# Re-tiling the score and attention-product steps from 800 to 1024 columns (seven steps over two full PSUM banks each), with theta and output projections kept on 800-column strips

A Trainium2 kernel in raw Bass, reviewed for correctness before it was run.

## The reference

~~~python
import numpy as np
import jax
import jax.numpy as jnp
def _softmax(x, axis=-1):
    return jax.nn.softmax(x, axis=axis)
def _gelu(x):
    return jax.nn.gelu(x, approximate=True)
def _silu(x):
    return jax.nn.silu(x)
def _sigmoid(x):
    return jax.nn.sigmoid(x)
def _layernorm(x, axis=-1, eps=1e-5):
    m = jnp.mean(x, axis=axis, keepdims=True)
    v = jnp.var(x, axis=axis, keepdims=True)
    return (x - m) / jnp.sqrt(v + eps)
def _scatter_add(tgt, idx, src, axis=0):
    return tgt.at[idx].add(src)
def _segment_sum(src, seg, n):
    return jax.ops.segment_sum(src, seg, n)
kernel_name = 'mk_conv_seq_d1_conv_nchw256_7085b4'
def setup_inputs(seed: int = 0):
    np.random.seed(seed)
    _w = jnp.asarray
    def _rec_inputs():
        import jax
        import jax.numpy as jnp
        _gk = jax.random.key(seed)
        x = -0.0006128 + 1 * jax.random.normal(jax.random.fold_in(_gk, 1), (2, 256, 80, 80), jnp.float32)
        return x
    x = _rec_inputs()
    def _L0_conv_setup():
        import jax, jax.numpy as jnp
        import numpy as np
        CHANNEL = 256
        REDUCTION = 2
        CI = CHANNEL // REDUCTION
        B, H, W = (2, 80, 80)
        def _proj(x, w, b):
            return jnp.einsum('bchw,oc->bohw', x, w) + b[None, :, None, None]
        key = jax.random.key(seed)
        ks = jax.random.split(key, 9)
        s = 0.05
        return {'x': jax.random.normal(ks[0], (B, CHANNEL, H, W), jnp.float32), 'g_w': jax.random.normal(ks[1], (CI, CHANNEL), jnp.float32) * s, 'g_b': jax.random.normal(ks[2], (CI,), jnp.float32) * s, 'theta_w': jax.random.normal(ks[3], (CI, CHANNEL), jnp.float32) * s, 'theta_b': jax.random.normal(ks[4], (CI,), jnp.float32) * s, 'phi_w': jax.random.normal(ks[5], (CI, CHANNEL), jnp.float32) * s, 'phi_b': jax.random.normal(ks[6], (CI,), jnp.float32) * s, 'W_w': jax.random.normal(ks[7], (CHANNEL, CI), jnp.float32) * s, 'W_b': jax.random.normal(ks[8], (CHANNEL,), jnp.float32) * s}
    _L0_conv_all = _L0_conv_setup()
    _L0_conv_in = {k: v for k, v in _L0_conv_all.items() if k in ('g_w', 'g_b', 'theta_w', 'theta_b', 'phi_w', 'phi_b', 'W_w', 'W_b', )}
    del _L0_conv_all
    return {
        "x": x,
        "L0_conv_g_w": _L0_conv_in["g_w"],
        "L0_conv_g_b": _L0_conv_in["g_b"],
        "L0_conv_theta_w": _L0_conv_in["theta_w"],
        "L0_conv_theta_b": _L0_conv_in["theta_b"],
        "L0_conv_phi_w": _L0_conv_in["phi_w"],
        "L0_conv_phi_b": _L0_conv_in["phi_b"],
        "L0_conv_W_w": _L0_conv_in["W_w"],
        "L0_conv_W_b": _L0_conv_in["W_b"],
    }
def reference(x, L0_conv_g_w, L0_conv_g_b, L0_conv_theta_w, L0_conv_theta_b, L0_conv_phi_w, L0_conv_phi_b, L0_conv_W_w, L0_conv_W_b):
    import jax
    import jax.numpy as jnp
    def _L0_conv_ref(x, g_w, g_b, theta_w, theta_b, phi_w, phi_b, W_w, W_b):
        import jax, jax.numpy as jnp
        import numpy as np
        CHANNEL = 256
        REDUCTION = 2
        CI = CHANNEL // REDUCTION
        B, H, W = (2, 80, 80)
        def _proj(x, w, b):
            return jnp.einsum('bchw,oc->bohw', x, w) + b[None, :, None, None]
        b, c, h, w = x.shape
        n = h * w
        g_x = _proj(x, g_w, g_b).reshape(b, CI, n).transpose(0, 2, 1)
        theta_x = _proj(x, theta_w, theta_b).reshape(b, CI, n).transpose(0, 2, 1)
        phi_x = _proj(x, phi_w, phi_b).reshape(b, CI, n)
        f = jnp.einsum('bnc,bcm->bnm', theta_x, phi_x)
        f_div_C = jax.nn.softmax(f, axis=1)
        y = jnp.einsum('bnm,bmc->bnc', f_div_C, g_x)
        y = y.transpose(0, 2, 1).reshape(b, CI, h, w)
        W_y = _proj(y, W_w, W_b)
        return W_y + x
    def _gn(v, G=32, eps=1e-5):
        B_, C_, H_, W_ = v.shape
        g = v.reshape(B_, G, C_ // G, H_, W_)
        m = jnp.mean(g, axis=(2, 3, 4), keepdims=True)
        s = jnp.var(g, axis=(2, 3, 4), keepdims=True)
        return ((g - m) / jnp.sqrt(s + eps)).reshape(v.shape)
    def _ln_c(v, eps=1e-6):
        m = jnp.mean(v, axis=1, keepdims=True)
        s = jnp.var(v, axis=1, keepdims=True)
        return (v - m) / jnp.sqrt(s + eps)
    def _ln_t(v, eps=1e-5):
        m = jnp.mean(v, axis=-1, keepdims=True)
        s = jnp.var(v, axis=-1, keepdims=True)
        return (v - m) / jnp.sqrt(s + eps)
    def _to_tokens(v):
        B_, C_, H_, W_ = v.shape
        return v.reshape(B_, C_, H_ * W_).transpose(0, 2, 1)
    def _from_tokens(t, like):
        B_, C_, H_, W_ = like.shape
        return t.transpose(0, 2, 1).reshape(B_, C_, H_, W_)
    x = _L0_conv_ref(x, L0_conv_g_w, L0_conv_g_b, L0_conv_theta_w, L0_conv_theta_b, L0_conv_phi_w, L0_conv_phi_b, L0_conv_W_w, L0_conv_W_b)
    return x
_drawn_inputs = setup_inputs
def setup_inputs(seed=0):
    import zlib
    import numpy as np
    out = dict(_drawn_inputs(seed))
    spreads = {}
    factors = {}
    for name, (base, spread) in spreads.items():
        noise = np.random.default_rng([zlib.crc32(name.encode()), seed]).standard_normal(out[name].shape)
        drawn = base * np.exp(spread * noise) if base else spread * noise
        out[name] = jnp.asarray(drawn.astype(out[name].dtype))
    for name, factor in factors.items():
        out[name] = (out[name] * factor).astype(out[name].dtype)
    return out
~~~

## The kernel before

This version passed the check below.

~~~python
import concourse.bass as bass
from concourse import mybir
from contextlib import ExitStack
def build_non_local_block(nc, x, g_wT, g_b, theta_wT, theta_b, phi_wT, phi_b, out_wT, out_b, out):
    f32, f32r = mybir.dt.float32, mybir.dt.float32r
    ACT, ALU, AX = mybir.ActivationFunctionType, mybir.AluOpType, mybir.AxisListType
    B, C, H, W = x.shape
    N = H * W
    P = 128
    CI = theta_wT.shape[1]
    assert CI == P
    KC = C // P
    HB = C // P
    TILES = N // P
    BANK = 512
    HALF = 400
    STEP = 2 * HALF
    STEPS = N // STEP
    CHUNK = 2 * STEP
    CHUNKS = N // CHUNK
    PROJ_AT = 5
    RECIP_AT = 4
    STAGES = 6
    BLOCKS = N // HALF
    USES = STEPS + 1
    xf = x.rearrange("b (k p) h w -> b p k (h w)", p=P)
    outf = out.rearrange("b (k p) h w -> b p k (h w)", p=P)
    ctx = ExitStack()
    with ctx:
        def sb(name, shape, dt=f32):
            return ctx.enter_context(nc.sbuf_tensor(name, shape, dt))
        def sem(name):
            return ctx.enter_context(nc.semaphore(name))
        w_theta = sb("w_theta", [P, KC, CI])
        w_phi = sb("w_phi", [P, KC, CI])
        w_g = sb("w_g", [P, KC, CI])
        w_out = sb("w_out", [CI, C])
        bias_theta = sb("bias_theta", [P, 1])
        bias_phi = sb("bias_phi", [P, 1])
        bias_out = sb("bias_out", [P, HB])
        bias_g = sb("bias_g", [P, CI])
        theta_hi = sb("theta_hi", [CI, N], f32r)
        theta_lo = sb("theta_lo", [CI, N], f32r)
        y_sum = sb("y_sum", [CI, N])
        scores = [sb(f"scores{i}", [P, N]) for i in range(2)]
        probs_hi = sb("probs_hi", [P, N], f32r)
        probs_lo = sb("probs_lo", [P, N], f32r)
        stage = sb("stage", [P, STAGES, KC, HALF])
        x_tile = [sb(f"x_tile{i}", [P, KC, P]) for i in range(2)]
        phi_full = sb("phi_full", [CI, P])
        phi_hi = [sb(f"phi_hi{i}", [CI, P], f32r) for i in range(2)]
        phi_lo = [sb(f"phi_lo{i}", [CI, P], f32r) for i in range(2)]
        g_full = [sb(f"g_full{i}", [P, CI]) for i in range(2)]
        g_scaled = sb("g_scaled", [P, CI])
        g_hi = [sb(f"g_hi{i}", [P, CI], f32r) for i in range(2)]
        g_lo = [sb(f"g_lo{i}", [P, CI], f32r) for i in range(2)]
        step_max = [sb(f"step_max{i}", [P, STEPS]) for i in range(2)]
        neg_max = [sb(f"neg_max{i}", [P, 1]) for i in range(2)]
        row_sum = [sb(f"row_sum{i}", [P, 1]) for i in range(2)]
        inv_sum = [sb(f"inv_sum{i}", [P, 1]) for i in range(2)]
        pair = [ctx.enter_context(nc.psum_tensor(f"pair{i}", [P, 2, BANK], f32)) for i in range(2)]
        y_pair = [ctx.enter_context(nc.psum_tensor(f"y_pair{i}", [P, 2, BANK], f32)) for i in range(2)]
        theta_weights_in = sem("theta_weights_in")
        weights_in = sem("weights_in")
        x_tile_in = [sem(f"x_tile_in{i}") for i in range(2)]
        stage_in = [sem(f"stage_in{i}") for i in range(STAGES)]
        stage_out = [sem(f"stage_out{i}") for i in range(STAGES)]
        spare_in = [sem(f"spare_in{i}") for i in range(CHUNKS)]
        spare_out = sem("spare_out")
        pair_filled = sem("pair_filled")
        pair_drained = sem("pair_drained")
        theta_hi_ready = sem("theta_hi_ready")
        phi_hi_ready = sem("phi_hi_ready")
        phi_ready = sem("phi_ready")
        max_ready = sem("max_ready")
        exp_done = sem("exp_done")
        inv_ready = sem("inv_ready")
        g_hi_ready = sem("g_hi_ready")
        g_ready = sem("g_ready")
        hi_ready = sem("hi_ready")
        lo_ready = sem("lo_ready")
        y_filled = sem("y_filled")
        y_added = sem("y_added")
        tail_lo_ready = sem("tail_lo_ready")
        LAST = B * TILES - 1
        assert STEPS % 2 == 0 and HB * STEPS % 2 == 0 and TILES % 2 == 0
        FIRST_PROJ = 4
        THETA_WEIGHTS, WEIGHTS = 2, 6
        def output_in(T):
            known = isinstance(T, int) and T > TILES and T <= LAST
            return T // TILES - 1 if known and T % TILES == 2 else None
        def runs(T):
            if not isinstance(T, int):
                return True, True, True, True
            return T <= LAST, 1 <= T <= LAST + 1, T >= 2, T < LAST
        def is_last(T):
            return isinstance(T, int) and T == LAST + 2
        BY_VECTOR = [(LAST - 1, CHUNKS - 1), (LAST, 0)]
        def by_pool(U, k):
            return not isinstance(U, int) or (U, k) not in BY_VECTOR
        def lo_count(U, k):
            before = sum(c <= (U, k) for c in BY_VECTOR) if isinstance(U, int) else 0
            return U * CHUNKS + k + 1 - before
        def since(T, first):
            return not isinstance(T, int) or T >= first
        def extra(T):
            return sum(STEPS * (T >= b * TILES) + HB * STEPS * (T > b * TILES + 2) for b in range(1, B))
        def period_base(T, e):
            return STEPS + 1 + USES * T + e
        def theta_base(b):
            return period_base(b * TILES, extra(b * TILES - 1)) if b else 0
        def theta_use(b, j):
            return theta_base(b) + j + (b == 0 and j >= FIRST_PROJ)
        def outputs_ahead(T, j):
            return 0 if output_in(T) is None else HB * j
        def projection(T, e):
            return period_base(T - 1, e) + PROJ_AT + outputs_ahead(T - 1, PROJ_AT)
        def use(T, j, e):
            late = j >= PROJ_AT and runs(T)[3]
            return period_base(T, e) + j + late + outputs_ahead(T, j + 1)
        def output_use(b, j, o):
            T = (b + 1) * TILES + 2
            if b < B - 1:
                return use(T, j, extra(T)) - HB + o
            return period_base(LAST + 1, extra(LAST)) - 1 + HB * j + o
        def buffer(par, idx):
            return (STEPS + 1 + par * USES + idx) % 2
        def step_buffer(T, par, j):
            return buffer(par, j + (j >= PROJ_AT and runs(T)[3]))
        def schedule(period, theta, Fori):
            for b in range(B):
                theta(b)
                first = b * TILES
                for T in range(first, first + 4):
                    period(T, T % 2, extra(T))
                with Fori(first + 4, first + TILES - 2 * (b == B - 1), 2) as T:
                    period(T, 0, extra(first + 4))
                    period(T + 1, 1, extra(first + 4))
            for T in range(LAST - 1, LAST + 3):
                period(T, T % 2, extra(LAST))
        def banks(ap, j):
            return ap[:, j * STEP:(j + 1) * STEP].rearrange("p (h c) -> p h c", h=2)
        def chunk(ap, k):
            return ap[:, k * CHUNK:(k + 1) * CHUNK]
        def theta_stage(b, i):
            return BLOCKS * b + i
        def output_stage(b, i):
            return BLOCKS * (2 + b) + i - 2 * SPARES * (b == B - 1 and i >= STAGES + 2 * SPARES)
        SPARES = CHUNKS
        spare = [chunk(scores[(LAST - 1) % 2], k).rearrange("p (k c) -> p k c", k=KC) for k in range(SPARES)]
        def spare_of(b, j):
            n = j - STAGES // 2
            return n if b == B - 1 and 0 <= n < SPARES else None
        assert B == 2 and BLOCKS % 2 == 0 and STAGES % 2 == 0
        block = ctx.enter_context(nc.Block())
        @block.sync
        def _(sp):
            def load_tile(b, t, par):
                T = b * TILES + t
                if since(T, 2):
                    sp.wait_ge(phi_ready, T - 1)
                sp.dma_start(x_tile[par][:, :, :], xf[b, :, :, bass.ds(t * P, P)]).then_inc(x_tile_in[par], 16)
            def load_stage(b, i, u):
                s = u % STAGES
                sp.dma_start(stage[:, s, :, :], xf[b, :, :, i * HALF:(i + 1) * HALF]).then_inc(stage_in[s], 16)
            def load_theta(b, i):
                u = theta_stage(b, i)
                if u >= STAGES:
                    n = u - STAGES
                    sp.wait_ge(pair_filled, theta_use(n // BLOCKS, n % BLOCKS // 2) + 1)
                load_stage(b, i, u)
            def stores_before(u):
                return 16 * sum(v % STAGES == u % STAGES for v in range(output_stage(0, 0), u))
            def load_residual(b, i):
                u = output_stage(b, i)
                if stores_before(u):
                    sp.wait_ge(stage_out[u % STAGES], stores_before(u))
                else:
                    sp.wait_ge(pair_filled, theta_use(B - 1, (BLOCKS + i - STAGES) // 2) + 1)
                load_stage(b, i, u)
            def load_spares():
                for n in range(SPARES):
                    k, j = n, n + STAGES // 2
                    if by_pool(LAST - 1, k):
                        sp.wait_ge(lo_ready, lo_count(LAST - 1, k))
                    else:
                        sp.wait_ge(tail_lo_ready, 1)
                    sp.dma_start(spare[n][:, :, :], xf[B - 1, :, :, j * STEP:(j + 1) * STEP]
                                 ).then_inc(spare_in[n], 16)
            def output(b):
                for i in range(BLOCKS):
                    if i % 2 == 0:
                        sp.wait_ge(pair_drained, output_use(b, i // 2, HB - 1) + 1)
                    n = spare_of(b, i // 2)
                    if n is None:
                        s = output_stage(b, i) % STAGES
                        sp.dma_start(outf[b, :, :, i * HALF:(i + 1) * HALF], stage[:, s, :, :]
                                     ).then_inc(stage_out[s], 16)
                    elif i % 2 == 0:
                        sp.dma_start(outf[b, :, :, i * HALF:i * HALF + STEP], spare[n][:, :, :]
                                     ).then_inc(spare_out, 16)
                    if b < B - 1 and i >= 1 and i - 1 + STAGES < BLOCKS:
                        load_residual(b, i - 1 + STAGES)
                    if b == B - 1 and STAGES <= i < STAGES + 2:
                        load_residual(b, i + 2 * SPARES)
            load_theta(0, 0)
            load_theta(0, 1)
            load_tile(0, 0, 0)
            load_tile(0, 1, 1)
            for i in range(2, BLOCKS):
                load_theta(0, i)
            for i in range(STAGES):
                load_theta(1, i)
            load_tile(0, 2, 0)
            load_tile(0, 3, 1)
            with sp.Fori(4, TILES - 1, 2) as t:
                load_tile(0, t, 0)
                load_tile(0, t + 1, 1)
            for t in range(3):
                load_tile(1, t, t % 2)
            for i in range(STAGES, BLOCKS):
                load_theta(1, i)
            for i in range(STAGES):
                load_residual(0, i)
            for t in (3, 4):
                load_tile(1, t, t % 2)
            output(0)
            load_tile(1, 5, 1)
            with sp.Fori(6, TILES - 1, 2) as t:
                load_tile(1, t, 0)
                load_tile(1, t + 1, 1)
            for i in range(STAGES):
                load_residual(1, i)
            load_spares()
            output(1)
            sp.wait_ge(spare_out, 16 * SPARES)
            for s in range(STAGES):
                u = output_stage(B - 1, BLOCKS) + (s - output_stage(B - 1, BLOCKS)) % STAGES
                sp.wait_ge(stage_out[s], stores_before(u))
        @block.tensor
        def _(pe):
            def await_pair(n):
                if since(n, 2):
                    pe.wait_ge(pair_drained, n - 1)
            def product(into, parts, at):
                for i, (stationary, moving) in enumerate(parts):
                    for h in range(2):
                        last = nc.tensor.matmul(into[:, h, 0:HALF], stationary[:, :],
                                                moving[:, at + h * HALF:at + (h + 1) * HALF],
                                                start=i == 0, stop=i == len(parts) - 1)
                return last
            def project(T, par, n, buf):
                await_pair(n)
                pe.wait_ge(x_tile_in[par], (T - par) * 8 + 16)
                for k in range(KC):
                    nc.tensor.matmul(pair[buf][:, 0, 0:P], w_phi[:, k, :], x_tile[par][:, k, :],
                                     start=k == 0, stop=k == KC - 1)
                for k in range(KC):
                    last = nc.tensor.matmul(pair[buf][:, 1, 0:CI], x_tile[par][:, k, :], w_g[:, k, :],
                                            start=k == 0, stop=k == KC - 1)
                last.then_inc(pair_filled, 1)
            def output_step(b, j):
                for o in range(HB):
                    n = output_use(b, j, o)
                    await_pair(n)
                    for h in range(2):
                        at = j * STEP + h * HALF
                        last = nc.tensor.matmul(pair[n % 2][:, h, 0:HALF], w_out[:, o * P:(o + 1) * P],
                                                y_sum[:, at:at + HALF], start=True, stop=True)
                    last.then_inc(pair_filled, 1)
            def last_output_step(j):
                pe.wait_ge(y_added, LAST * STEPS + j + 1)
                output_step(B - 1, j)
            def period(T, par, e):
                own, _, products, proj = runs(T)
                for j in range(STEPS):
                    if j == PROJ_AT and proj:
                        project(T + 1, 1 - par, projection(T + 1, e), buffer(par, PROJ_AT))
                    if output_in(T) is not None:
                        pe.wait_ge(y_added, (T - 3) * STEPS + j + 1)
                        output_step(output_in(T), j)
                    if own:
                        await_pair(use(T, j, e))
                        if j == 0:
                            pe.wait_ge(phi_ready, T + 1)
                        if isinstance(T, int) and T % TILES == 0:
                            pe.wait_ge(pair_drained, theta_use(T // TILES, j) + 1)
                        parts = ((phi_lo[par], theta_hi), (phi_hi[par], theta_lo), (phi_hi[par], theta_hi))
                        product(pair[step_buffer(T, par, j)], parts, j * STEP).then_inc(pair_filled, 1)
                    if products:
                        if j == 0:
                            pe.wait_ge(g_ready, T - 1)
                        if j % 2 == 0 and not by_pool(T - 2, j // 2):
                            pe.wait_ge(tail_lo_ready, BY_VECTOR.index((T - 2, j // 2)) + 1)
                        elif j % 2 == 0:
                            pe.wait_ge(lo_ready, lo_count(T - 2, j // 2))
                        if since(T, 3) or j >= 2:
                            pe.wait_ge(y_added, (T - 2) * STEPS + j - 1)
                        parts = ((g_lo[par], probs_hi), (g_hi[par], probs_lo), (g_hi[par], probs_hi))
                        product(y_pair[j % 2], parts, j * STEP).then_inc(y_filled, 1)
                    if is_last(T) and j:
                        last_output_step(j - 1)
                if is_last(T):
                    last_output_step(STEPS - 1)
            def theta(b):
                if b == 0:
                    pe.wait_ge(theta_weights_in, 16 * THETA_WEIGHTS)
                for j in range(STEPS):
                    if b == 0 and j == FIRST_PROJ:
                        pe.wait_ge(weights_in, 16 * WEIGHTS)
                        project(0, 0, FIRST_PROJ, FIRST_PROJ % 2)
                    n = theta_use(b, j)
                    await_pair(n)
                    for h in range(2):
                        u = theta_stage(b, 2 * j + h)
                        pe.wait_ge(stage_in[u % STAGES], 16 * (u // STAGES + 1))
                        for k in range(KC):
                            last = nc.tensor.matmul(pair[n % 2][:, h, 0:HALF], w_theta[:, k, :],
                                                    stage[:, u % STAGES, k, :],
                                                    start=k == 0, stop=k == KC - 1)
                    last.then_inc(pair_filled, 1)
            schedule(period, theta, pe.Fori)
        @block.scalar
        def _(act):
            def load_weight(dst, src):
                return act.dma_start(dst[:, :, :], src.rearrange("(k p) c -> p k c", p=P))
            load_weight(w_theta, theta_wT).then_inc(theta_weights_in, 16)
            act.dma_start(bias_theta[:, :], theta_b.rearrange("(p a) -> p a", a=1)).then_inc(theta_weights_in, 16)
            load_weight(w_phi, phi_wT).then_inc(weights_in, 16)
            load_weight(w_g, g_wT).then_inc(weights_in, 16)
            act.dma_start(bias_phi[:, :], phi_b.rearrange("(p a) -> p a", a=1)).then_inc(weights_in, 16)
            act.dma_start(bias_g[:, :], g_b.partition_broadcast(P)).then_inc(weights_in, 16)
            act.dma_start(w_out[:, :], out_wT).then_inc(weights_in, 16)
            act.dma_start(bias_out[:, :], out_b).then_inc(weights_in, 16)
            def round_hi(U, q, k):
                act.wait_ge(exp_done, U + 1)
                if since(U, 1):
                    act.wait_ge(y_filled, (U - 1) * STEPS + 2 * k + 2)
                nc.scalar.activation(chunk(probs_hi, k), chunk(scores[q], k), ACT.Copy).then_inc(hi_ready, 1)
            def round_phi(T, par, n):
                act.wait_ge(pair_drained, n + 1)
                nc.scalar.activation(phi_hi[par][:, :], phi_full[:, :], ACT.Copy).then_inc(phi_hi_ready, 1)
            def scale_g(U, q):
                act.wait_ge(inv_ready, U + 1)
                if since(U, 1):
                    act.wait_ge(g_ready, U)
                nc.scalar.activation(g_scaled[:, :], g_full[q][:, :], ACT.Copy, scale=inv_sum[q][:, :])
                if since(U, 2):
                    act.wait_ge(y_filled, (U - 1) * STEPS)
                nc.scalar.activation(g_hi[q][:, :], g_full[q][:, :], ACT.Copy,
                                     scale=inv_sum[q][:, :]).then_inc(g_hi_ready, 1)
            def period(T, par, e):
                _, softmax, _, proj = runs(T)
                U, q = T - 1, 1 - par
                if softmax:
                    act.wait_ge(max_ready, U + 1)
                    nc.scalar.activation(scores[q][:, :], scores[q][:, :], ACT.Exp, bias=neg_max[q][:, :],
                                         accum_out=row_sum[q][:, :]).then_inc(exp_done, 1)
                    round_hi(U, q, 0)
                    scale_g(U, q)
                    round_hi(U, q, 1)
                if proj:
                    round_phi(T + 1, 1 - par, projection(T + 1, e))
                if softmax:
                    round_hi(U, q, 2)
                    round_hi(U, q, 3)
            def theta(b):
                if b == 0:
                    act.wait_ge(theta_weights_in, 16 * THETA_WEIGHTS)
                for j in range(STEPS):
                    if b == 0 and j == FIRST_PROJ + 1:
                        round_phi(0, 0, FIRST_PROJ)
                    n = theta_use(b, j)
                    act.wait_ge(pair_filled, n + 1)
                    nc.scalar.activation(banks(theta_hi, j), pair[n % 2][:, :, 0:HALF], ACT.Identity,
                                         bias=bias_theta[:, :]).then_inc(theta_hi_ready, 1)
            schedule(period, theta, act.Fori)
        @block.gpsimd
        def _(pool):
            def lo_part(U, q, k):
                pool.wait_ge(hi_ready, U * CHUNKS + k + 1)
                nc.gpsimd.tensor_tensor(chunk(probs_lo, k), chunk(scores[q], k),
                                        chunk(probs_hi, k).bitcast(f32), ALU.subtract).then_inc(lo_ready, 1)
            def phi_part(T, par):
                pool.wait_ge(phi_hi_ready, T + 1)
                nc.gpsimd.tensor_tensor(phi_lo[par][:, :], phi_full[:, :], phi_hi[par][:, :].bitcast(f32),
                                        ALU.subtract).then_inc(phi_ready, 1)
            def period(T, par, e):
                _, softmax, _, proj = runs(T)
                U, q = T - 1, 1 - par
                if softmax and by_pool(U, 0):
                    lo_part(U, q, 0)
                if softmax:
                    pool.wait_ge(g_hi_ready, U + 1)
                    nc.gpsimd.tensor_tensor(g_lo[q][:, :], g_scaled[:, :], g_hi[q][:, :].bitcast(f32),
                                            ALU.subtract).then_inc(g_ready, 1)
                if proj:
                    phi_part(T + 1, 1 - par)
                if softmax:
                    for k in range(1, CHUNKS):
                        if by_pool(U, k):
                            lo_part(U, q, k)
            def theta(b):
                if b == 0:
                    phi_part(0, 0)
            schedule(period, theta, pool.Fori)
        @block.vector
        def _(dve):
            def take_projection(T, par, n, buf):
                dve.wait_ge(pair_filled, n + 1)
                if since(T, 2):
                    dve.wait_ge(g_hi_ready, T - 1)
                nc.vector.tensor_tensor(g_full[par][:, :], pair[buf][:, 1, 0:CI], bias_g[:, :], ALU.add)
                if since(T, 1):
                    dve.wait_ge(phi_ready, T)
                nc.vector.tensor_scalar(phi_full[:, :], pair[buf][:, 0, 0:P], bias_phi[:, :], None,
                                        ALU.add).then_inc(pair_drained, 1)
            def output_step(b, j):
                n = spare_of(b, j)
                if n is None:
                    for h in range(2):
                        u = output_stage(b, 2 * j + h)
                        dve.wait_ge(stage_in[u % STAGES], 16 * (u // STAGES + 1))
                    s = output_stage(b, 2 * j) % STAGES
                    halves = [stage[:, s:s + 2, o, :] for o in range(HB)]
                else:
                    dve.wait_ge(spare_in[n], 16)
                    halves = [spare[n][:, o, :].rearrange("p (h c) -> p h c", h=2) for o in range(HB)]
                for o, columns in enumerate(halves):
                    n = output_use(b, j, o)
                    dve.wait_ge(pair_filled, n + 1)
                    nc.vector.scalar_tensor_tensor(out=columns, in0=pair[n % 2][:, :, 0:HALF],
                                                   scalar=bias_out[:, o:o + 1], in1=columns,
                                                   op0=ALU.add, op1=ALU.add).then_inc(pair_drained, 1)
            def tail_lo_part(U, k):
                dve.wait_ge(hi_ready, U * CHUNKS + k + 1)
                nc.vector.tensor_tensor(chunk(probs_lo, k), chunk(scores[U % 2], k),
                                        chunk(probs_hi, k).bitcast(f32), ALU.subtract).then_inc(tail_lo_ready, 1)
            def invert_sum(T, q):
                dve.wait_ge(exp_done, T)
                nc.vector.reciprocal(inv_sum[q][:, :], row_sum[q][:, :]).then_inc(inv_ready, 1)
            def period(T, par, e):
                own, softmax, products, proj = runs(T)
                for j in range(STEPS):
                    if is_last(T + 1) and j == 2:
                        tail_lo_part(*BY_VECTOR[0])
                    if is_last(T + 1) and j == STEPS - 2:
                        invert_sum(T, 1 - par)
                    if j == RECIP_AT and own and softmax:
                        invert_sum(T, 1 - par)
                    if j == PROJ_AT and proj:
                        take_projection(T + 1, 1 - par, projection(T + 1, e), buffer(par, PROJ_AT))
                    if output_in(T) is not None:
                        output_step(output_in(T), j)
                    if own:
                        dve.wait_ge(pair_filled, use(T, j, e) + 1)
                        if since(T, 2) and j % 2 == 0:
                            dve.wait_ge(lo_ready, (T - 2) * CHUNKS + j // 2 + 1)
                        nc.vector.tensor_scalar(banks(scores[par], j), pair[step_buffer(T, par, j)][:, :, 0:HALF],
                                                0.0, None, ALU.add, ALU.max,
                                                accum_out=step_max[par][:, j:j + 1]).then_inc(pair_drained, 1)
                    if products:
                        dve.wait_ge(y_filled, (T - 2) * STEPS + j + 1)
                        if isinstance(T, int) and T % TILES == 2:
                            made = nc.vector.tensor_copy(banks(y_sum, j), y_pair[j % 2][:, :, 0:HALF])
                        else:
                            made = nc.vector.tensor_tensor(banks(y_sum, j), y_pair[j % 2][:, :, 0:HALF],
                                                           banks(y_sum, j), ALU.add)
                        made.then_inc(y_added, 1)
                    if is_last(T) and j:
                        output_step(B - 1, j - 1)
                if is_last(T):
                    output_step(B - 1, STEPS - 1)
                if is_last(T + 1):
                    tail_lo_part(*BY_VECTOR[1])
                if own:
                    dve.wait_ge(pair_drained, use(T, STEPS - 1, e) + 1)
                    nc.vector.tensor_reduce(neg_max[par][:, :], step_max[par][:, :], AX.X, ALU.max,
                                            negate=True).then_inc(max_ready, 1)
            def theta(b):
                if b == 0:
                    dve.wait_ge(theta_weights_in, 16 * THETA_WEIGHTS)
                for j in range(STEPS):
                    if b == 0 and j == FIRST_PROJ:
                        dve.wait_ge(weights_in, 16 * WEIGHTS)
                        take_projection(0, 0, FIRST_PROJ, FIRST_PROJ % 2)
                    n = theta_use(b, j)
                    dve.wait_ge(theta_hi_ready, b * STEPS + j + 1)
                    nc.vector.scalar_tensor_tensor(out=banks(theta_lo, j), in0=pair[n % 2][:, :, 0:HALF],
                                                   scalar=bias_theta[:, :], in1=banks(theta_hi, j).bitcast(f32),
                                                   op0=ALU.add, op1=ALU.subtract).then_inc(pair_drained, 1)
            schedule(period, theta, dve.Fori)
_OUT = ((2, 256, 80, 80), 'float32')
def kernel(x, L0_conv_g_w, L0_conv_g_b, L0_conv_theta_w, L0_conv_theta_b, L0_conv_phi_w, L0_conv_phi_b,
           L0_conv_W_w, L0_conv_W_b):
    import numpy as _np
    import concourse.bacc as _bacc
    from concourse import mybir as _mybir
    from concourse.bass_utils import run_bass_kernel_spmd as _run
    nc = _bacc.Bacc("TRN2", target_bir_lowering=False, num_devices=1)
    given = {
        "x": x, "g_wT": L0_conv_g_w.T, "g_b": L0_conv_g_b, "theta_wT": L0_conv_theta_w.T,
        "theta_b": L0_conv_theta_b, "phi_wT": L0_conv_phi_w.T, "phi_b": L0_conv_phi_b,
        "out_wT": L0_conv_W_w.T, "out_b": L0_conv_W_b.reshape(-1, 128).T,
    }
    arrays, args = {}, []
    for name, value in given.items():
        a = _np.ascontiguousarray(value)
        arrays[f"in_{name}_dram"] = a
        args.append(nc.dram_tensor(f"in_{name}_dram", a.shape, _mybir.dt.from_np(a.dtype), kind="ExternalInput").ap())
    shape, dtype = _OUT
    args.append(nc.dram_tensor("out_0_dram", shape, _mybir.dt.from_np(_np.dtype(dtype)), kind="ExternalOutput").ap())
    build_non_local_block(nc, *args)
    r = _run(nc, [arrays], core_ids=[0])
    return r.results[0]["out_0_dram"]
~~~

## The change

The score and attention products now fill both 512-column banks of a PSUM pair, so each tile takes seven steps over the 6400 columns instead of eight, with a last step of 256 columns. This should cut instruction count and per-instruction overhead on the tensor and vector engines. The theta projection, the residual load and the output projection keep their 400-column blocks, two to a "strip". New helpers translate between steps, strips and the four uneven softmax chunks, and the pair-use numbering and waits are rewritten to match.

~~~diff
--- before.py
+++ after.py
@@ -12,18 +12,21 @@
     KC = C // P
     HB = C // P
     TILES = N // P
     BANK = 512
+    PAIR = 2 * BANK
+    STEPS = -(-N // PAIR)
+    CHUNK_STEPS = ((0,), (1, 2), (3, 4), (5, 6))
+    CHUNKS = len(CHUNK_STEPS)
+    assert [j for steps in CHUNK_STEPS for j in steps] == list(range(STEPS))
+    PROJ_AT = 4
+    RECIP_AT = 3
+    USES = STEPS + 1
     HALF = 400
-    STEP = 2 * HALF
-    STEPS = N // STEP
-    CHUNK = 2 * STEP
-    CHUNKS = N // CHUNK
-    PROJ_AT = 5
-    RECIP_AT = 4
+    STRIP = 2 * HALF
+    STRIPS = N // STRIP
     STAGES = 6
     BLOCKS = N // HALF
-    USES = STEPS + 1
     xf = x.rearrange("b (k p) h w -> b p k (h w)", p=P)
     outf = out.rearrange("b (k p) h w -> b p k (h w)", p=P)
     ctx = ExitStack()
     with ctx:
@@ -57,16 +60,17 @@
         step_max = [sb(f"step_max{i}", [P, STEPS]) for i in range(2)]
         neg_max = [sb(f"neg_max{i}", [P, 1]) for i in range(2)]
         row_sum = [sb(f"row_sum{i}", [P, 1]) for i in range(2)]
         inv_sum = [sb(f"inv_sum{i}", [P, 1]) for i in range(2)]
-        pair = [ctx.enter_context(nc.psum_tensor(f"pair{i}", [P, 2, BANK], f32)) for i in range(2)]
-        y_pair = [ctx.enter_context(nc.psum_tensor(f"y_pair{i}", [P, 2, BANK], f32)) for i in range(2)]
+        pair = [ctx.enter_context(nc.psum_tensor(f"pair{i}", [P, PAIR], f32)) for i in range(2)]
+        y_pair = [ctx.enter_context(nc.psum_tensor(f"y_pair{i}", [P, PAIR], f32)) for i in range(2)]
+        halves = [pair[i][:, :].rearrange("p (h c) -> p h c", h=2)[:, :, 0:HALF] for i in range(2)]
         theta_weights_in = sem("theta_weights_in")
         weights_in = sem("weights_in")
         x_tile_in = [sem(f"x_tile_in{i}") for i in range(2)]
         stage_in = [sem(f"stage_in{i}") for i in range(STAGES)]
         stage_out = [sem(f"stage_out{i}") for i in range(STAGES)]
-        spare_in = [sem(f"spare_in{i}") for i in range(CHUNKS)]
+        spare_in = [sem(f"spare_in{i}") for i in range(N // (KC * STRIP))]
         spare_out = sem("spare_out")
         pair_filled = sem("pair_filled")
         pair_drained = sem("pair_drained")
         theta_hi_ready = sem("theta_hi_ready")
@@ -82,9 +86,21 @@
         y_filled = sem("y_filled")
         y_added = sem("y_added")
         tail_lo_ready = sem("tail_lo_ready")
         LAST = B * TILES - 1
-        assert STEPS % 2 == 0 and HB * STEPS % 2 == 0 and TILES % 2 == 0
+        assert HB * STRIPS % 2 == 0 and STRIPS % 2 == 0 and TILES % 2 == 0
+        def start(j):
+            return j * PAIR
+        def end(j):
+            return min(N, (j + 1) * PAIR)
+        def step_of(column):
+            return column // PAIR
+        def chunk_of(j):
+            return next((k for k, steps in enumerate(CHUNK_STEPS) if steps[0] == j), None)
+        def strips_ahead(j):
+            return sum(i * STRIP < end(j) for i in range(STRIPS))
+        def strips_behind(j):
+            return start(j) // STRIP
         FIRST_PROJ = 4
         THETA_WEIGHTS, WEIGHTS = 2, 6
         def output_in(T):
             known = isinstance(T, int) and T > TILES and T <= LAST
@@ -103,29 +119,30 @@
             return U * CHUNKS + k + 1 - before
         def since(T, first):
             return not isinstance(T, int) or T >= first
         def extra(T):
-            return sum(STEPS * (T >= b * TILES) + HB * STEPS * (T > b * TILES + 2) for b in range(1, B))
+            return sum(STRIPS * (T >= b * TILES) + HB * STRIPS * (T > b * TILES + 2) for b in range(1, B))
         def period_base(T, e):
-            return STEPS + 1 + USES * T + e
+            return STRIPS + 1 + USES * T + e
         def theta_base(b):
             return period_base(b * TILES, extra(b * TILES - 1)) if b else 0
         def theta_use(b, j):
             return theta_base(b) + j + (b == 0 and j >= FIRST_PROJ)
         def outputs_ahead(T, j):
-            return 0 if output_in(T) is None else HB * j
+            return 0 if output_in(T) is None else HB * strips_ahead(j)
         def projection(T, e):
-            return period_base(T - 1, e) + PROJ_AT + outputs_ahead(T - 1, PROJ_AT)
+            return period_base(T - 1, e) + PROJ_AT + outputs_ahead(T - 1, PROJ_AT - 1)
         def use(T, j, e):
             late = j >= PROJ_AT and runs(T)[3]
-            return period_base(T, e) + j + late + outputs_ahead(T, j + 1)
+            return period_base(T, e) + j + late + outputs_ahead(T, j)
         def output_use(b, j, o):
             T = (b + 1) * TILES + 2
             if b < B - 1:
-                return use(T, j, extra(T)) - HB + o
+                ahead = next(i for i in range(STEPS) if strips_ahead(i) > j)
+                return use(T, ahead, extra(T)) - HB * (strips_ahead(ahead) - j) + o
             return period_base(LAST + 1, extra(LAST)) - 1 + HB * j + o
         def buffer(par, idx):
-            return (STEPS + 1 + par * USES + idx) % 2
+            return (STRIPS + 1 + par * USES + idx) % 2
         def step_buffer(T, par, j):
             return buffer(par, j + (j >= PROJ_AT and runs(T)[3]))
         def schedule(period, theta, Fori):
             for b in range(B):
@@ -137,18 +154,23 @@
                     period(T, 0, extra(first + 4))
                     period(T + 1, 1, extra(first + 4))
             for T in range(LAST - 1, LAST + 3):
                 period(T, T % 2, extra(LAST))
-        def banks(ap, j):
-            return ap[:, j * STEP:(j + 1) * STEP].rearrange("p (h c) -> p h c", h=2)
+        def y_buffer(par, j):
+            return (par * STEPS + j) % 2
+        def columns_of(ap, j):
+            return ap[:, start(j):end(j)]
         def chunk(ap, k):
-            return ap[:, k * CHUNK:(k + 1) * CHUNK]
+            return ap[:, start(CHUNK_STEPS[k][0]):end(CHUNK_STEPS[k][-1])]
+        def strip(ap, j):
+            return ap[:, j * STRIP:(j + 1) * STRIP].rearrange("p (h c) -> p h c", h=2)
         def theta_stage(b, i):
             return BLOCKS * b + i
         def output_stage(b, i):
             return BLOCKS * (2 + b) + i - 2 * SPARES * (b == B - 1 and i >= STAGES + 2 * SPARES)
-        SPARES = CHUNKS
-        spare = [chunk(scores[(LAST - 1) % 2], k).rearrange("p (k c) -> p k c", k=KC) for k in range(SPARES)]
+        SPARES = N // (KC * STRIP)
+        spare = [scores[(LAST - 1) % 2][:, n * KC * STRIP:(n + 1) * KC * STRIP].rearrange("p (k c) -> p k c", k=KC)
+                 for n in range(SPARES)]
         def spare_of(b, j):
             n = j - STAGES // 2
             return n if b == B - 1 and 0 <= n < SPARES else None
         assert B == 2 and BLOCKS % 2 == 0 and STAGES % 2 == 0
@@ -179,14 +201,16 @@
                     sp.wait_ge(pair_filled, theta_use(B - 1, (BLOCKS + i - STAGES) // 2) + 1)
                 load_stage(b, i, u)
             def load_spares():
                 for n in range(SPARES):
-                    k, j = n, n + STAGES // 2
+                    j = n + STAGES // 2
+                    last_step = step_of((n + 1) * KC * STRIP - 1)
+                    k = next(k for k in range(CHUNKS) if last_step in CHUNK_STEPS[k])
                     if by_pool(LAST - 1, k):
                         sp.wait_ge(lo_ready, lo_count(LAST - 1, k))
                     else:
                         sp.wait_ge(tail_lo_ready, 1)
-                    sp.dma_start(spare[n][:, :, :], xf[B - 1, :, :, j * STEP:(j + 1) * STEP]
+                    sp.dma_start(spare[n][:, :, :], xf[B - 1, :, :, j * STRIP:(j + 1) * STRIP]
                                  ).then_inc(spare_in[n], 16)
             def output(b):
                 for i in range(BLOCKS):
                     if i % 2 == 0:
@@ -196,9 +220,9 @@
                         s = output_stage(b, i) % STAGES
                         sp.dma_start(outf[b, :, :, i * HALF:(i + 1) * HALF], stage[:, s, :, :]
                                      ).then_inc(stage_out[s], 16)
                     elif i % 2 == 0:
-                        sp.dma_start(outf[b, :, :, i * HALF:i * HALF + STEP], spare[n][:, :, :]
+                        sp.dma_start(outf[b, :, :, i * HALF:i * HALF + STRIP], spare[n][:, :, :]
                                      ).then_inc(spare_out, 16)
                     if b < B - 1 and i >= 1 and i - 1 + STAGES < BLOCKS:
                         load_residual(b, i - 1 + STAGES)
                     if b == B - 1 and STAGES <= i < STAGES + 2:
@@ -241,72 +265,73 @@
         def _(pe):
             def await_pair(n):
                 if since(n, 2):
                     pe.wait_ge(pair_drained, n - 1)
-            def product(into, parts, at):
+            def product(into, parts, j):
                 for i, (stationary, moving) in enumerate(parts):
-                    for h in range(2):
-                        last = nc.tensor.matmul(into[:, h, 0:HALF], stationary[:, :],
-                                                moving[:, at + h * HALF:at + (h + 1) * HALF],
-                                                start=i == 0, stop=i == len(parts) - 1)
+                    for at in range(start(j), end(j), BANK):
+                        width = min(BANK, N - at)
+                        last = nc.tensor.matmul(into[:, at - start(j):at - start(j) + width], stationary[:, :],
+                                                moving[:, at:at + width], start=i == 0, stop=i == len(parts) - 1)
                 return last
             def project(T, par, n, buf):
                 await_pair(n)
                 pe.wait_ge(x_tile_in[par], (T - par) * 8 + 16)
                 for k in range(KC):
-                    nc.tensor.matmul(pair[buf][:, 0, 0:P], w_phi[:, k, :], x_tile[par][:, k, :],
+                    nc.tensor.matmul(pair[buf][:, 0:P], w_phi[:, k, :], x_tile[par][:, k, :],
                                      start=k == 0, stop=k == KC - 1)
                 for k in range(KC):
-                    last = nc.tensor.matmul(pair[buf][:, 1, 0:CI], x_tile[par][:, k, :], w_g[:, k, :],
+                    last = nc.tensor.matmul(pair[buf][:, BANK:BANK + CI], x_tile[par][:, k, :], w_g[:, k, :],
                                             start=k == 0, stop=k == KC - 1)
                 last.then_inc(pair_filled, 1)
-            def output_step(b, j):
+            def output_strip(b, j):
+                pe.wait_ge(y_added, ((b + 1) * TILES - 1) * STEPS + step_of((j + 1) * STRIP - 1) + 1)
                 for o in range(HB):
                     n = output_use(b, j, o)
                     await_pair(n)
                     for h in range(2):
-                        at = j * STEP + h * HALF
-                        last = nc.tensor.matmul(pair[n % 2][:, h, 0:HALF], w_out[:, o * P:(o + 1) * P],
+                        at = j * STRIP + h * HALF
+                        last = nc.tensor.matmul(halves[n % 2][:, h, :], w_out[:, o * P:(o + 1) * P],
                                                 y_sum[:, at:at + HALF], start=True, stop=True)
                     last.then_inc(pair_filled, 1)
-            def last_output_step(j):
-                pe.wait_ge(y_added, LAST * STEPS + j + 1)
-                output_step(B - 1, j)
             def period(T, par, e):
                 own, _, products, proj = runs(T)
                 for j in range(STEPS):
                     if j == PROJ_AT and proj:
                         project(T + 1, 1 - par, projection(T + 1, e), buffer(par, PROJ_AT))
                     if output_in(T) is not None:
-                        pe.wait_ge(y_added, (T - 3) * STEPS + j + 1)
-                        output_step(output_in(T), j)
+                        for i in range(strips_ahead(j - 1) if j else 0, strips_ahead(j)):
+                            output_strip(output_in(T), i)
                     if own:
                         await_pair(use(T, j, e))
                         if j == 0:
                             pe.wait_ge(phi_ready, T + 1)
                         if isinstance(T, int) and T % TILES == 0:
-                            pe.wait_ge(pair_drained, theta_use(T // TILES, j) + 1)
+                            pe.wait_ge(pair_drained, theta_use(T // TILES, (end(j) - 1) // STRIP) + 1)
                         parts = ((phi_lo[par], theta_hi), (phi_hi[par], theta_lo), (phi_hi[par], theta_hi))
-                        product(pair[step_buffer(T, par, j)], parts, j * STEP).then_inc(pair_filled, 1)
+                        product(pair[step_buffer(T, par, j)], parts, j).then_inc(pair_filled, 1)
                     if products:
                         if j == 0:
                             pe.wait_ge(g_ready, T - 1)
-                        if j % 2 == 0 and not by_pool(T - 2, j // 2):
-                            pe.wait_ge(tail_lo_ready, BY_VECTOR.index((T - 2, j // 2)) + 1)
-                        elif j % 2 == 0:
-                            pe.wait_ge(lo_ready, lo_count(T - 2, j // 2))
+                        k = chunk_of(j)
+                        if k is not None and by_pool(T - 2, k):
+                            pe.wait_ge(lo_ready, lo_count(T - 2, k))
+                        elif k is not None:
+                            pe.wait_ge(tail_lo_ready, BY_VECTOR.index((T - 2, k)) + 1)
                         if since(T, 3) or j >= 2:
                             pe.wait_ge(y_added, (T - 2) * STEPS + j - 1)
                         parts = ((g_lo[par], probs_hi), (g_hi[par], probs_lo), (g_hi[par], probs_hi))
-                        product(y_pair[j % 2], parts, j * STEP).then_inc(y_filled, 1)
+                        product(y_pair[y_buffer(par, j)], parts, j).then_inc(y_filled, 1)
                     if is_last(T) and j:
-                        last_output_step(j - 1)
+                        for i in range(strips_behind(j - 1), strips_behind(j)):
+                            output_strip(B - 1, i)
                 if is_last(T):
-                    last_output_step(STEPS - 1)
+                    for i in range(strips_behind(STEPS - 1), STRIPS):
+                        output_strip(B - 1, i)
             def theta(b):
                 if b == 0:
                     pe.wait_ge(theta_weights_in, 16 * THETA_WEIGHTS)
-                for j in range(STEPS):
+                for j in range(STRIPS):
                     if b == 0 and j == FIRST_PROJ:
                         pe.wait_ge(weights_in, 16 * WEIGHTS)
                         project(0, 0, FIRST_PROJ, FIRST_PROJ % 2)
                     n = theta_use(b, j)
@@ -314,9 +339,9 @@
                     for h in range(2):
                         u = theta_stage(b, 2 * j + h)
                         pe.wait_ge(stage_in[u % STAGES], 16 * (u // STAGES + 1))
                         for k in range(KC):
-                            last = nc.tensor.matmul(pair[n % 2][:, h, 0:HALF], w_theta[:, k, :],
+                            last = nc.tensor.matmul(halves[n % 2][:, h, :], w_theta[:, k, :],
                                                     stage[:, u % STAGES, k, :],
                                                     start=k == 0, stop=k == KC - 1)
                     last.then_inc(pair_filled, 1)
             schedule(period, theta, pe.Fori)
@@ -334,9 +359,9 @@
             act.dma_start(bias_out[:, :], out_b).then_inc(weights_in, 16)
             def round_hi(U, q, k):
                 act.wait_ge(exp_done, U + 1)
                 if since(U, 1):
-                    act.wait_ge(y_filled, (U - 1) * STEPS + 2 * k + 2)
+                    act.wait_ge(y_filled, (U - 1) * STEPS + CHUNK_STEPS[k][-1] + 1)
                 nc.scalar.activation(chunk(probs_hi, k), chunk(scores[q], k), ACT.Copy).then_inc(hi_ready, 1)
             def round_phi(T, par, n):
                 act.wait_ge(pair_drained, n + 1)
                 nc.scalar.activation(phi_hi[par][:, :], phi_full[:, :], ACT.Copy).then_inc(phi_hi_ready, 1)
@@ -366,14 +391,14 @@
                     round_hi(U, q, 3)
             def theta(b):
                 if b == 0:
                     act.wait_ge(theta_weights_in, 16 * THETA_WEIGHTS)
-                for j in range(STEPS):
+                for j in range(STRIPS):
                     if b == 0 and j == FIRST_PROJ + 1:
                         round_phi(0, 0, FIRST_PROJ)
                     n = theta_use(b, j)
                     act.wait_ge(pair_filled, n + 1)
-                    nc.scalar.activation(banks(theta_hi, j), pair[n % 2][:, :, 0:HALF], ACT.Identity,
+                    nc.scalar.activation(strip(theta_hi, j), halves[n % 2], ACT.Identity,
                                          bias=bias_theta[:, :]).then_inc(theta_hi_ready, 1)
             schedule(period, theta, act.Fori)
         @block.gpsimd
         def _(pool):
@@ -409,28 +434,28 @@
             def take_projection(T, par, n, buf):
                 dve.wait_ge(pair_filled, n + 1)
                 if since(T, 2):
                     dve.wait_ge(g_hi_ready, T - 1)
-                nc.vector.tensor_tensor(g_full[par][:, :], pair[buf][:, 1, 0:CI], bias_g[:, :], ALU.add)
+                nc.vector.tensor_tensor(g_full[par][:, :], pair[buf][:, BANK:BANK + CI], bias_g[:, :], ALU.add)
                 if since(T, 1):
                     dve.wait_ge(phi_ready, T)
-                nc.vector.tensor_scalar(phi_full[:, :], pair[buf][:, 0, 0:P], bias_phi[:, :], None,
+                nc.vector.tensor_scalar(phi_full[:, :], pair[buf][:, 0:P], bias_phi[:, :], None,
                                         ALU.add).then_inc(pair_drained, 1)
-            def output_step(b, j):
+            def output_strip(b, j):
                 n = spare_of(b, j)
                 if n is None:
                     for h in range(2):
                         u = output_stage(b, 2 * j + h)
                         dve.wait_ge(stage_in[u % STAGES], 16 * (u // STAGES + 1))
                     s = output_stage(b, 2 * j) % STAGES
-                    halves = [stage[:, s:s + 2, o, :] for o in range(HB)]
+                    parts = [stage[:, s:s + 2, o, :] for o in range(HB)]
                 else:
                     dve.wait_ge(spare_in[n], 16)
-                    halves = [spare[n][:, o, :].rearrange("p (h c) -> p h c", h=2) for o in range(HB)]
-                for o, columns in enumerate(halves):
+                    parts = [spare[n][:, o, :].rearrange("p (h c) -> p h c", h=2) for o in range(HB)]
+                for o, columns in enumerate(parts):
                     n = output_use(b, j, o)
                     dve.wait_ge(pair_filled, n + 1)
-                    nc.vector.scalar_tensor_tensor(out=columns, in0=pair[n % 2][:, :, 0:HALF],
+                    nc.vector.scalar_tensor_tensor(out=columns, in0=halves[n % 2],
                                                    scalar=bias_out[:, o:o + 1], in1=columns,
                                                    op0=ALU.add, op1=ALU.add).then_inc(pair_drained, 1)
             def tail_lo_part(U, k):
                 dve.wait_ge(hi_ready, U * CHUNKS + k + 1)
@@ -450,28 +475,33 @@
                         invert_sum(T, 1 - par)
                     if j == PROJ_AT and proj:
                         take_projection(T + 1, 1 - par, projection(T + 1, e), buffer(par, PROJ_AT))
                     if output_in(T) is not None:
-                        output_step(output_in(T), j)
+                        for i in range(strips_ahead(j - 1) if j else 0, strips_ahead(j)):
+                            output_strip(output_in(T), i)
                     if own:
                         dve.wait_ge(pair_filled, use(T, j, e) + 1)
-                        if since(T, 2) and j % 2 == 0:
-                            dve.wait_ge(lo_ready, (T - 2) * CHUNKS + j // 2 + 1)
-                        nc.vector.tensor_scalar(banks(scores[par], j), pair[step_buffer(T, par, j)][:, :, 0:HALF],
+                        if since(T, 2) and chunk_of(j) is not None:
+                            dve.wait_ge(lo_ready, (T - 2) * CHUNKS + chunk_of(j) + 1)
+                        nc.vector.tensor_scalar(columns_of(scores[par], j),
+                                                pair[step_buffer(T, par, j)][:, 0:end(j) - start(j)],
                                                 0.0, None, ALU.add, ALU.max,
                                                 accum_out=step_max[par][:, j:j + 1]).then_inc(pair_drained, 1)
                     if products:
                         dve.wait_ge(y_filled, (T - 2) * STEPS + j + 1)
+                        products_of = y_pair[y_buffer(par, j)][:, 0:end(j) - start(j)]
                         if isinstance(T, int) and T % TILES == 2:
-                            made = nc.vector.tensor_copy(banks(y_sum, j), y_pair[j % 2][:, :, 0:HALF])
+                            made = nc.vector.tensor_copy(columns_of(y_sum, j), products_of)
                         else:
-                            made = nc.vector.tensor_tensor(banks(y_sum, j), y_pair[j % 2][:, :, 0:HALF],
-                                                           banks(y_sum, j), ALU.add)
+                            made = nc.vector.tensor_tensor(columns_of(y_sum, j), products_of,
+                                                           columns_of(y_sum, j), ALU.add)
                         made.then_inc(y_added, 1)
                     if is_last(T) and j:
-                        output_step(B - 1, j - 1)
+                        for i in range(strips_behind(j - 1), strips_behind(j)):
+                            output_strip(B - 1, i)
                 if is_last(T):
-                    output_step(B - 1, STEPS - 1)
+                    for i in range(strips_behind(STEPS - 1), STRIPS):
+                        output_strip(B - 1, i)
                 if is_last(T + 1):
                     tail_lo_part(*BY_VECTOR[1])
                 if own:
                     dve.wait_ge(pair_drained, use(T, STEPS - 1, e) + 1)
@@ -479,16 +509,16 @@
                                             negate=True).then_inc(max_ready, 1)
             def theta(b):
                 if b == 0:
                     dve.wait_ge(theta_weights_in, 16 * THETA_WEIGHTS)
-                for j in range(STEPS):
+                for j in range(STRIPS):
                     if b == 0 and j == FIRST_PROJ:
                         dve.wait_ge(weights_in, 16 * WEIGHTS)
                         take_projection(0, 0, FIRST_PROJ, FIRST_PROJ % 2)
                     n = theta_use(b, j)
-                    dve.wait_ge(theta_hi_ready, b * STEPS + j + 1)
-                    nc.vector.scalar_tensor_tensor(out=banks(theta_lo, j), in0=pair[n % 2][:, :, 0:HALF],
-                                                   scalar=bias_theta[:, :], in1=banks(theta_hi, j).bitcast(f32),
+                    dve.wait_ge(theta_hi_ready, b * STRIPS + j + 1)
+                    nc.vector.scalar_tensor_tensor(out=strip(theta_lo, j), in0=halves[n % 2],
+                                                   scalar=bias_theta[:, :], in1=strip(theta_hi, j).bitcast(f32),
                                                    op0=ALU.add, op1=ALU.subtract).then_inc(pair_drained, 1)
             schedule(period, theta, dve.Fori)
 _OUT = ((2, 256, 80, 80), 'float32')
 def kernel(x, L0_conv_g_w, L0_conv_g_b, L0_conv_theta_w, L0_conv_theta_b, L0_conv_phi_w, L0_conv_phi_b,
~~~

## The check

The check is the build for the chip, then a run in the instruction-level simulator with its race detector on. The run must end, and the outputs must be finite and agree with the reference within bounds. The ways it can end:

A. it passes
B. a data race: two accesses to the same memory (SBUF, PSUM or DRAM) that nothing orders, a PSUM bank conflict among them
C. a semaphore race: a wait that different increments can meet, or an increment or clear that is not ordered with a wait and can change what the wait sees
D. deadlock or hang: instructions wait on each other for ever, whether the build finds the cycle, the simulator stops, or the run times out
E. NaN or inf turns up in an output or on the way
F. wrong values: finite, but they differ from the reference by more than the check allows
G. a read of memory that was never written or still holds another tile's data, or an access out of bounds
H. the build refuses the kernel: no space, an operand or instruction that the hardware rules do not allow, or a check of the builder such as low-precision accumulation
I. the chip stops the program with an error

## The review, before the run

Constants: `STEPS`=7, `USES`=8, `STRIPS`=8, `SPARES`=4, `LAST`=99. The chunks cover columns 0–1024, 1024–3072, 3072–5120 and 5120–6400.

**Pair numbering, the riskiest area.**
- Theta(0) takes 8 strips and one projection, uses 0–8, and `period_base(0,0)`=9.
- A normal period takes 7 steps and one projection, which is 8. Period 49 ends at 408 and theta(1) takes 409–416. `period_base(50,8)`=417.
- Period 52 starts at 433. `strips_ahead` is 2,3,4,6,7,8,8.
  - Strips 0 and 1 take 433–436 and step 0 takes 437.
  - Strip 2 takes 438–439 and step 1 takes 440.
  - Strip 3 takes 441–442 and step 2 takes 443.
  - Strips 4 and 5 take 444–447 and step 3 takes 448.
  - The projection takes 449, strip 6 takes 450–451 and step 4 takes 452.
  - Strip 7 takes 453–454, and steps 5 and 6 take 455 and 456.
  - `period_base(53,24)`=457, so nothing is skipped or repeated.
- Period 99 has no projection and takes 825–831. The final `output_use` starts at 832.
- Every base is odd and all extras are even, so `buffer` agrees with `n % 2`. PE and DVE walk projection, strips and own step in the same order.

**y_pair.** Seven is odd, so `j % 2` alone would break between tiles. `y_buffer` uses `(par * STEPS + j) % 2`, which is the parity of (T-2)*7+j. The wait for `(T - 2) * STEPS + j - 1` frees the product two back.

**y_sum across mismatched widths.** In period 52 every strip beginning before `end(j)` is drained by DVE before it overwrites step j. Strip 1 (800–1600) goes out with step 0. PE first waits for `step_of((j + 1) * STRIP - 1) + 1` of tile 49. In period 101 the strips issued after product j end at or before `start(j)`: strips 3 and 4 at j=4 need step 3 at most. The remaining strip 7 waits for `y_added` 700.

**Scores and probs.**
- DVE waits on `lo_ready` at the first step of each chunk (0, 1, 3, 5).
- ACT overwrites a chunk of `probs_hi` only after `CHUNK_STEPS[k][-1] + 1` products, which is the last reader.
- Pool inherits that order through `hi_ready`.

**Spares.** These are still 1600 columns, so spares 0, 1 and 3 straddle chunks. Their last steps are 1, 3, 4, 6, giving chunks 1, 2, 2, 3. SP waits for `lo_ready` 394, 395, 395, then `tail_lo_ready` 1. Spare 3 (4800–6400) also needs chunk 2, which the earlier SP waits cover.

**Tail counts.** Pool gives 393–395 for tile 98 and 396–398 for tile 99, equal to `lo_count`. DVE supplies (98,3) at step 2 of period 100, before PE needs it at step 5. DVE supplies (99,0) after that loop, before PE period 101 begins.

**Theta.** For T=0 and 50 PE waits for strip `(end(j) - 1) // STRIP`: 1,2,3,5,6,7,7. Theta(1) overwrites after `pair_filled`, so PE has finished period 49.

**Deadlock.** `RECIP_AT`=3 waits for exp of tile T-1, which needs only work from period T-1. The projection at 4 waits for `g_hi_ready`. That needs the reciprocal and PE's product 0 of the same period, both earlier. SP's residual loads for strip j need strip j-2 drained at most.

**PSUM and build.** The score and attention matmuls are 512 or 256 wide, each inside one bank, with `start` once per bank. The four PSUM tensors are still 4 KiB each, eight banks in all. The PSUM skill page allows a matmul output of at most one bank, and 512 fp32 is exactly that. DVE already read across two banks before. The last step reads only 0:256, so no unwritten PSUM is read. The local list `halves` became `parts`, so the outer `halves` is not shadowed.

**Numerics.** The same products and the same hi/lo split are used. The row sum still comes from one exp over the whole row.

Least trust: the `output_use` arithmetic in period 52, where strips and steps interleave unevenly. It closes with the numbers above.

A 91%, B 3%, C 1%, D 2%, E 0.5%, F 1%, G 0.5%, H 1%, I 0%.
Forecast: A.

## The result

The version passed the check.

## Why

The edit puts three widths over the same 6400 columns: 1024-column steps, 800-column strips and uneven chunks. It passes because each crossing between widths was recomputed.

**Use numbers.** `pair_filled` and `pair_drained` are single counters, so PE and DVE must give every use of a pair the same number. A normal period has seven steps and a projection, so `USES` is 8. Theta(1) takes 409 to 416, and period 52 starts at 433.

In period 52, `strips_ahead` gives 2, 3, 4, 6, 7, 8, 8. Strips 0 and 1 take 433 to 436 and step 0 takes 437. The projection is `433 + PROJ_AT + 12` = 449, step 4 is 452 and step 6 is 456. Period 53 starts at 457, so no number is skipped or used twice. `projection` must use `outputs_ahead(T - 1, PROJ_AT - 1)`, because strip 6 comes after it. With `PROJ_AT` there, it would be 451, the number of strip 6's second half (not run).

**Parity of the y pair.** A tile now has seven products. `return (par * STEPS + j) % 2` follows the running count, so the wait on `(T - 2) * STEPS + j - 1` frees the product that last used that buffer. With the old `j % 2`, step 6 of one tile and step 0 of the next would share buffer 0 back to back. The wait does not cover the drain of step 6, so PE could overwrite it too early (not run).

**y_sum.** In period 52 DVE overwrites columns by step, while PE reads them by strip. Both engines first handle every strip that begins before `end(j)`. DVE's wait on `pair_filled` in `output_strip` therefore puts the reads before the copy. Had strip 1 (800 to 1600) been left for step 1, nothing would have kept step 0's copy from overwriting columns 800 to 1024 before PE read them (not run). In the tail, `strips_behind` picks strips that end at or before `start(j)`, whose products are already issued, and `output_strip` waits for the step that holds the strip's last column.

**Spares.** A spare is 1600 columns and no longer a chunk. The wait follows the last column through `last_step = step_of((n + 1) * KC * STRIP - 1)`. This gives chunks 1, 2, 2 and 3, so the waits are 394, 395 and 395 on `lo_ready`, then 1 on `tail_lo_ready`. With the old `k = n`, spare 0 would wait for 393, which covers only columns 0 to 1024, and its load could land while columns 1024 to 1600 were still being read (not run).

**Softmax chunks.** `round_hi` waits for `CHUNK_STEPS[k][-1] + 1` products of the preceding tile, which is the chunk's last reader. DVE and PE wait at the chunk's first step through `chunk_of`. DVE's wait for chunk 1 moves from step 2 to step 1. Its producers depend on products of tile T-3, which PE issues in period T-1, and on no work later than that period, so the earlier wait closes no cycle.

**Theta.** `theta_use(T // TILES, (end(j) - 1) // STRIP)` waits for strips 1, 2, 3, 5, 6, 7, 7. These are the strips that hold each step's last column. The wait on strip j would have named too few columns, but `await_pair` just before it already requires strips 0 to 6 drained at step 0 and all eight from step 1 on, so that slip alone would not have shown (not run).

**Banks.** Each matmul of the score and attention products is 512 or 256 columns wide and starts on a bank boundary, and each group sets `start` once per bank. DVE reads only `0:end(j) - start(j)`, so the last step does not touch the second bank.

The pass covers one run. It reports neither the margin of the outputs nor any time saved. The slips above are arguments from the code.

## On a chip

The simulator pass leaves the speed gain unshown, since no timing appears above. On the chip, the Trainium skill's PSUM page says that two engines in one bank and quadrant at once are not arbitrated, raise an error and can give wrong data, so the alternation of `pair` and `y_pair` carries the same burden there.

## The review in hindsight

The review was right. What decided it was numbering period 52 use by use, from 433 to 456, and finding that period 53 starts at 457. That is the one place where steps, strips and a projection interleave unevenly, and the review named it as the least trusted. It also worked the spare waits and the `y_buffer` parity out with numbers, two of the places where the old expressions would have failed.

One argument is thin. The deadlock paragraph covers the reciprocal, the projection and the residual loads, but not DVE's `lo_ready` wait for chunk 1, which now comes at step 1 instead of step 2. The review lists that wait only as an ordering. It is safe, because the chunk's producers depend on no work later than period T-1.

## What to carry to other kernels

When one loop's tile width changes and its neighbours keep theirs, map every wait through columns: a writer must wait for the last reader of each column it writes, and a reader for the last writer of each column it reads. Where a wait names the last column alone, check that the other columns are finished by then: spare 3 spans chunk 2, finished by the Pool engine, and chunk 3, finished by the Vector engine, and its own wait covers chunk 3 alone. Recheck every expression that relied on an even trip count, such as a buffer picked by `j % 2`. Where one semaphore counts several kinds of use, write out the numbers for the period with the most mixed order, and confirm that the next period starts right after.
